# A change to a kernel

A Trainium2 kernel in Tile for eight cores. Each change is traced through the code before it is run; then its result is given, and at the end why.

## The inputs

From the reference program:

~~~python
kernel_name = 'mk_flamingo_gated_d1_seqx_r4_e72141'
~~~

The reference program's inputs, by name, type and shape, before any split over the cores:

~~~text
x: bfloat16 [8, 512, 256]
ctx_512: bfloat16 [8, 1601, 128]
g_xattn: bfloat16 [1]
g_ffn: bfloat16 [1]
L0_xattn_Wk: bfloat16 [256, 256]
L0_xattn_bk: bfloat16 [256]
L0_xattn_Wq: bfloat16 [256, 256]
L0_xattn_bq: bfloat16 [256]
L0_xattn_Wv: bfloat16 [256, 256]
L0_xattn_bv: bfloat16 [256]
L0_xattn_Wck: bfloat16 [128, 256]
L0_xattn_bck: bfloat16 [256]
L0_xattn_Wcq: bfloat16 [256, 256]
L0_xattn_bcq: bfloat16 [256]
L0_xattn_Wcv: bfloat16 [128, 256]
L0_xattn_bcv: bfloat16 [256]
L0_xattn_Wp: bfloat16 [256, 256]
L0_xattn_bp: bfloat16 [256]
L0_ffn_router_W: bfloat16 [2, 256, 6]
L0_ffn_router_b: bfloat16 [2, 6]
L0_ffn_gate_bias: bfloat16 [2, 6]
L0_ffn_exp_Wup: bfloat16 [6, 256, 256]
L0_ffn_exp_bup: bfloat16 [6, 256]
L0_ffn_exp_Wg: bfloat16 [6, 256, 256]
L0_ffn_exp_bg: bfloat16 [6, 256]
L0_ffn_exp_Wdown: bfloat16 [6, 256, 256]
L0_ffn_exp_bdown: bfloat16 [6, 256]
L0_ffn_share_Wup: bfloat16 [256, 512]
L0_ffn_share_bup: bfloat16 [512]
L0_ffn_share_Wg: bfloat16 [256, 256]
L0_ffn_share_bg: bfloat16 [256]
L0_ffn_share_Wdown: bfloat16 [256, 256]
L0_ffn_share_bdown: bfloat16 [256]
L0_ffn_norm_w: bfloat16 [2, 256]
~~~

## The kernel

This version passes the check below. Parts that the changes do not touch are left out, as marked.

~~~python
import concourse.bass as bass
from concourse import mybir
BF = mybir.dt.bfloat16
F32 = mybir.dt.float32
I32 = mybir.dt.int32
H16 = mybir.dt.float16
F32R = mybir.dt.float32r
AF = mybir.ActivationFunctionType
OP = mybir.AluOpType
AX = mybir.AxisListType
PSUM = bass.MemoryType.PSUM
T = 512
NK = 1601
NKT = 13
SAFE2 = (60.0 / 0.25) ** 2
H = 16
E = 6
def input_shard_spec():
    b = ("core_a", "core_b", "hbm")
    return {"x": (b, None, None), "ctx_512": (b, None, None)}
def kernel(tc, ins, outs):
    nc = tc.nc
    out = outs[0]
    ctxs = []
    def pool(**kw):
        c = tc.tile_pool(**kw)
        p = c.__enter__()
        ctxs.append(c)
        return p
    cst = pool(name="cst", bufs=1)
    wrk = pool(name="wrk", bufs=2)
    pp = pool(name="pp", bufs=5)
    ps_a = pool(name="ps_a", bufs=2, space=PSUM)
    ps_m = pool(name="ps_m", bufs=2, space=PSUM)
    ps_s_ctx = tc.tile_pool(name="ps_s", bufs=2, space=PSUM)
    ps_s = ps_s_ctx.__enter__()
    def mm_tile(shape, dt=F32):
        return ps_m.tile(shape, dt, name="mm", tag="mm")
    ident = cst.tile([128, 128], BF, name="ident")
# ... lines 40 to 42 left out
    rows1 = cst.tile([8, 128], BF, name="rows1")
    ctx_sb = cst.tile([128, NKT, 128], BF, name="ctx_sb")
    nc.vector.memset(ctx_sb[:, 12, :], 0.0)
    identh = cst.tile([128, 128], H16, name="identh")
# ... lines 47 to 49 left out
    ones_r = cst.tile([1, 128], H16, name="ones_r")
    nc.vector.memset(ones_r[:], 1.0)
    zfull = cst.tile([128, 512], BF, name="zfull")
    nc.gpsimd.memset(zfull[:], 0.0)
    zrow = cst.tile([1, 512], BF, name="zrow")
    nc.vector.memset(zrow[:], 0.0)
    blk = cst.tile([128, 8], F32, name="blk")
    nc.vector.tensor_reduce(blk[:], ident[:].rearrange("p (a b) -> p a b", b=16), op=OP.add, axis=AX.X)
    blkw = cst.tile([128, 216], BF, name="blkw")
    nc.gpsimd.memset(blkw[:], 0.0)
    ones32 = cst.tile([32, 128], BF, name="ones32")
    nc.vector.memset(ones32[:], 1.0)
    x_sb = cst.tile([128, 4, 256], BF, name="x_sb")
# ... lines 63 to 65 left out
    def load_w(name, rows=256, cols=256, eng=None):
        t = cst.tile([128, rows // 128, cols], BF, name="w_" + name)
        (eng or nc.sync).dma_start(out=t[:], in_=ins[name][:, :].rearrange("(c p) n -> p c n", p=128))
        return t
# ... lines 70 to 84 left out
    rows2 = cst.tile([34, 128], BF, name="rows2")
# ... lines 86 to 92 left out
    bprow = cst.tile([1, 256], BF, name="bprow")
    ld(out=bprow[:], in_=ins["L0_xattn_bp"][:].unsqueeze(0))
    bdn = cst.tile([8, 256], BF, name="bdn")
# ... lines 96 to 98 left out
    gts = cst.tile([128, 2], BF, name="gts")
    ld(out=gts[:, 0:1], in_=ins["g_xattn"][:].partition_broadcast(128))
    ld(out=gts[:, 1:2], in_=ins["g_ffn"][:].partition_broadcast(128))
    rbb = cst.tile([128, 2, 2, 6], BF, name="rbb")
    ld(out=rbb[:, :, 0, :], in_=ins["L0_ffn_router_b"][:, :].partition_broadcast(128))
    ld(out=rbb[:, :, 1, :], in_=ins["L0_ffn_gate_bias"][:, :].partition_broadcast(128))
    nwb = cst.tile([128, 2, 256], BF, name="nwb")
    ld(out=nwb[:], in_=ins["L0_ffn_norm_w"][:, :].partition_broadcast(128))
    rw = cst.tile([128, 2, 2, 6], BF, name="rw")
    ld(out=rw[:], in_=ins["L0_ffn_router_W"][:, :, :].rearrange("j (c p) e -> p j c e", p=128))
    pt = mm_tile([128, 16], BF)
    nc.tensor.transpose(pt[:, 0:8], rows1[:], ident[0:8, 0:8])
    bqk = cst.tile([128, 8], F32, name="bqk")
    nc.vector.tensor_copy(bqk[:], pt[:, 0:8])
    mhalf = cst.tile([128, 2], F32, name="mhalf")
    nc.gpsimd.memset(mhalf[:], -0.5)
    def rsqrt(dst, src, n, tag):
# ... lines 116 to 118 left out
        hb = wrk.tile([128, n], F32, name="rs_h", tag="rs_h" + tag)
        nc.vector.tensor_scalar(hb[:], src, -0.5, None, op0=OP.mult)
        i = wrk.tile([128, n], I32, name="rs_i", tag="rs_i" + tag)
# ... lines 122 to 124 left out
        for it in range(2):
            t = wrk.tile([128, n], F32, name="rs_t", tag="rs_t" + tag)
            nc.vector.tensor_tensor(t[:], y, y, op=OP.mult)
            nc.vector.tensor_tensor(t[:], t[:], hb[:], op=OP.mult)
            o = dst if it == 1 else wrk.tile([128, n], F32, name="rs_y", tag="rs_y" + tag)[:]
            nc.vector.scalar_tensor_tensor(o, t[:], 1.5, y, op0=OP.add, op1=OP.mult)
            y = o
    def layernorm(dsts, srcs, tag, zero=None):
        n = len(srcs)
        mv = wrk.tile([128, n, 2], F32, name="ln_mv", tag="ln_mv" + tag)
        for i in range(n):
            st = wrk.tile([128, 6], F32, name="ln_st", tag="ln_st")
            nc.vector.bn_stats(st[:], srcs[i])
            nc.vector.bn_aggr(mv[:, i, :], st[:])
        ve = wrk.tile([128, n], F32, name="ln_ve", tag="ln_ve" + tag)
# ... lines 140 to 143 left out
        r = wrk.tile([128, n], F32, name="ln_r", tag="ln_r" + tag)
# ... lines 145 to 147 left out
    xn = cst.tile([128, 4, 256], H16, name="xn")
    xnT = cst.tile([128, 2, T], H16, name="xnT")
    def ln_half(ch, eng):
        ts = range(2 * ch, 2 * ch + 2)
        layernorm([xn[:, t, :] for t in ts], [x_sb[:, t, :] for t in ts], "a")
        ptx = mm_tile([128, 2, 256], H16)
        for c in range(2):
            for u, t in enumerate(ts):
                nc.tensor.transpose(ptx[:, c, 128 * u:128 * u + 128], xn[:, t, 128 * c:128 * c + 128], identh[:])
        eng(xnT[:, :, 256 * ch:256 * ch + 256], ptx[:])
    ctxT = cst.tile([128, NKT * 128], BF, name="ctxT")
    def ctx_t(q, eng):
        n = 4 if q < 3 else 1
        ptx = mm_tile([128, 512], BF)
        for t in range(n):
            nc.tensor.transpose(ptx[:, 128 * t:128 * t + 128], ctx_sb[:, 4 * q + t, :], ident[:])
        eng(ctxT[:, 512 * q:512 * q + 128 * n], ptx[:, 0:128 * n])
    ctx_t(0, nc.scalar.copy)
    ln_half(0, nc.vector.tensor_copy)
    identf = cst.tile([128, 128], F32, name="identf")
    nc.gpsimd.tensor_copy(identf[:], identh[:])
    nc.gpsimd.tensor_copy(blkw[:, 104:112], blk[:])
    def vec_bias(dst, src, col):
        nc.vector.tensor_scalar(dst, src, bqk[:, col:col + 1], None, op0=OP.add)
    def act_bias(dst, src, col):
        nc.scalar.activation(dst, src, AF.Identity, bias=bqk[:, col:col + 1])
    qz = {k: [cst.tile([128, 2, 8, 256], H16, name=f"qz{k}{G}", tag=f"qz{k}{G}") for G in range(2)] for k in "sc"}
    kT = {"s": [cst.tile([128, T], H16, name=f"kT{G}") for G in range(2)],
          "c": [cst.tile([128, NKT * 128], H16, name=f"ckT{G}") for G in range(2)]}
    for G in range(2):
        nc.gpsimd.memset(kT["c"][G][:, NK:], 0.0)
    vS = cst.tile([128, 4, H, 17], H16, name="vS")
    vC = cst.tile([128, NKT, H, 17], H16, name="vC")
    nc.gpsimd.memset(vS[:, :, :, 16], 1.0)
    nc.gpsimd.memset(vC[:, :, :, 16], 1.0)
    qraw = {k: [cst.tile([128, T], H16, name=f"q{k}{G}") for G in range(2)] for k in "sc"}
    def proj_x(w, G, ch, bi, dst, evac=None):
        p = mm_tile([128, 256])
        for c in range(2):
            nc.tensor.matmul(p[:], w[:, c, 128 * G:128 * G + 128], xnT[:, c, 256 * ch:256 * ch + 256],
                             start=(c == 0), stop=(c == 1))
        (evac or vec_bias)(dst[:, 256 * ch:256 * ch + 256], p[:], bi + G)
    def proj_q(kind, G, ch, evac=None):
        w, bi = (wq, 0) if kind == "s" else (wcq, 2)
        proj_x(w, G, ch, bi, qraw[kind][G], evac)
    def mask_q(kind, G, ch, heads):
        for h in heads:
            nc.vector.tensor_scalar(qz[kind][G][:, ch, h, :], qraw[kind][G][:, 256 * ch:256 * ch + 256],
                                    blk[:, h:h + 1], None, op0=OP.mult)
    def proj_k(G, ch, evac=None):
        proj_x(wk, G, ch, 4, kT["s"][G], evac)
    def proj_ck(G, q, evac=None):
        n = 512 if q < 3 else NK - 1536
        p = mm_tile([128, 512])
        nc.tensor.matmul(p[:, 0:n], wck[:, 0, 128 * G:128 * G + 128], ctxT[:, 512 * q:512 * q + n], start=True, stop=True)
        (evac or vec_bias)(kT["c"][G][:, 512 * q:512 * q + n], p[:, 0:n], 6 + G)
    def proj_vs(ch):
        t = 2 * ch
        p = mm_tile([128, 2, 256])
        for u in range(2):
            for c in range(2):
                nc.tensor.matmul(p[:, u, :], xnT[:, c, 128 * (t + u):128 * (t + u) + 128], wv[:, c, :],
                                 start=(c == 0), stop=(c == 1))
        nc.vector.tensor_copy(vS[:, t:t + 2, :, 0:16], p[:].rearrange("p t (h d) -> p t h d", d=16))
    def proj_vc(t):
        m = min(2, NKT - t)
        p = mm_tile([128, 2, 256])
        for u in range(m):
            nc.tensor.matmul(p[:, u, :], ctxT[:, 128 * (t + u):128 * (t + u) + 128], wcv[:, 0, :], start=True, stop=True)
        nc.vector.tensor_copy(vC[:, t:t + m, :, 0:16], p[:, 0:m, :].rearrange("p t (h d) -> p t h d", d=16))
# ... lines 218 to 232 left out
    def need_pv(kind, kt):
        if kind == "c" and kt % 2 == 0:
            proj_vc(kt)
        elif kind == "s" and kt == 0:
            proj_vs(0)
    flag_i = cst.tile([1, 1], I32, name="flag_i")
    flag_v = []
    def phase_a_fill():
# ... lines 241 to 270 left out
        yield
        pieces = [qraw["s"][0][:], qraw["s"][1][:], qraw["c"][0][:], qraw["c"][1][:], kT["s"][0][:], kT["s"][1][:]]
        for q in range(4):
            n = 512 if q < 3 else NK - 1536
            for G in range(2):
                pieces.append(kT["c"][G][:, 512 * q:512 * q + n])
        npc = len(pieces)
        pn = mm_tile([8 * npc, 512])
        sqs = {}
        masks = [(k, G, hs) for k in "cs" for G in range(2) for hs in (range(4), range(4, 8))]
        for i in range(npc + 2):
            if i < npc:
                sq = wrk.tile([128, 512], BF, name="sq", tag="sq", bufs=3)
                n = pieces[i].shape[-1]
                nc.vector.tensor_tensor(sq[:, 0:n], pieces[i], pieces[i], op=OP.mult)
                sqs[i] = (sq, n)
            if i < len(masks):
                mask_q(masks[i][0], masks[i][1], 1, masks[i][2])
            if i >= 2:
                sq, n = sqs.pop(i - 2)
                o = 8 * (i - 2)
                nc.tensor.matmul(pn[:, 0:n], blkw[:, 104 - o:104 - o + 8 * npc], sq[:, 0:n], start=(i == 2),
                                 stop=(i == npc + 1), skip_group_check=True)
            yield
        nm = wrk.tile([8 * npc, 1], F32, name="nm", tag="nm", bufs=1)
        nc.vector.tensor_reduce(nm[:], pn[:], op=OP.max, axis=AX.X)
        yield
        yield
        p = mm_tile([1, 8 * npc])
        nc.tensor.matmul(p[:], nm[:], identf[0:8 * npc, 0:8 * npc], start=True, stop=True)
        yield
        row = wrk.tile([1, 14, 8], F32, name="nrow", tag="nrow", bufs=1)
        nc.vector.tensor_copy(row[:, 0:npc, :].rearrange("p a b -> p (a b)"), p[:])
        for i in (8, 10, 12):
            nc.vector.tensor_tensor(row[:, 6:8, :], row[:, 6:8, :], row[:, i:i + 2, :], op=OP.max)
        nc.vector.tensor_tensor(row[:, 0:4, :], row[:, 0:4, :], row[:, 4:8, :], op=OP.mult)
        f1 = wrk.tile([1, 2], BF, name="f1", tag="f1", bufs=1)
        f2 = wrk.tile([1, 1], F32, name="f2", tag="f2", bufs=1)
        nc.vector.tensor_reduce(f2[:], row[:, 0:4, :], op=OP.max, axis=AX.XY)
        nc.vector.tensor_scalar(f2[:], f2[:], SAFE2, None, op0=OP.is_le)
        nc.vector.tensor_scalar(f1[:, 0:1], f2[:], -1.0, 1.0, op0=OP.mult, op1=OP.add)
        nc.vector.tensor_copy(flag_i[:], f1[:, 0:1])
        yield
        yield
        yield
        ET = mybir.EngineType
        with tc.manual_schedule(engines={ET.PE, ET.DVE, ET.Activation}):
            flag_v.append(nc.values_load(flag_i[0:1, 0:1], min_val=0, max_val=1))
            nc.vector.tensor_copy(rwf[:], rw[:])
            nc.scalar.activation(bfh[:], bff[:], AF.Copy, scale=0.5)
        yield
    bff = cst.tile([128, 34], F32, name="bff")
    bfh = cst.tile([128, 34], F32, name="bfh")
    brow = cst.tile([1, 256], H16, name="brow")
    tg = cst.tile([128, 2], F32, name="tg")
    rwf = cst.tile([128, 2, 2, 6], F32R, name="rwf")
    def ffn_prep():
        pt = mm_tile([128, 64], BF)
        nc.tensor.transpose(pt[:, 0:34], rows2[:], ident[0:34, 0:34])
        nc.vector.tensor_copy(bff[:], pt[:, 0:34])
        nc.scalar.activation(tg[:], gts[:], AF.Tanh)
        yield
        bvs = cst.tile([128, 2], H16, name="bvs")
        nc.vector.tensor_tensor(bvs[:], bff[:, 30:32], bff[:, 32:34], op=OP.add)
        pb = mm_tile([1, 256])
        for c in range(2):
            nc.tensor.matmul(pb[:], bvs[:, c:c + 1], wp[:, c, :], start=(c == 0), stop=(c == 1))
        nc.vector.tensor_tensor(brow[:], pb[:], bprow[:], op=OP.add)
        yield
    def tile_r(name, cols=256):
        return cst.tile([128, 2, cols], F32R, name="w_" + name)
    def load_r(t, name, e=None):
        src = ins[name][:, :] if e is None else ins[name][e, :, :]
        nc.gpsimd.tensor_copy(t[0:1, 0, 0:1], kT["c"][0][0:1, 0:1])
        nc.gpsimd.dma_start(out=t[:], in_=src.rearrange("(c p) n -> p c n", p=128))
    swup = tile_r("swup", 512)
    swg = tile_r("swg")
    swd = tile_r("swd")
    swdh = tile_r("swdh")
    ew = {}
    for n in ("Wup", "Wg", "Wdown"):
        ew[n] = [cst.tile([128, 2, 256], F32R, name=f"e{n}{e}") for e in range(E)]
    sel = cst.tile([8, 8, 128], H16, name="sel")
    def weight_loads():
        load_r(swup, "L0_ffn_share_Wup")
        yield
        load_r(swg, "L0_ffn_share_Wg")
        yield
        load_r(swd, "L0_ffn_share_Wdown")
        yield
        for e in range(E):
            for n in ("Wup", "Wg", "Wdown"):
                load_r(ew[n][e], "L0_ffn_exp_" + n, e)
                yield
            if e == 0:
                nc.gpsimd.tensor_scalar(swdh[:], swd[:].bitcast(F32), 0.5, None, op0=OP.mult)
                nc.gpsimd.memset(sel[:], 0.0)
                nc.gpsimd.affine_select(out=sel[:], in_=sel[:], compare_op=OP.not_equal, fill=1.0, base=0,
                                        pattern=[[-1, 8], [0, 128]], channel_multiplier=1)
                yield
    every = cst.tile([128, 8, 512], BF, name="every")
    def attention(chs, ys, mT=None, first=False, last_acc=None, deferred=None):
        W, nt = 256, 2
        items = []
        for ch in chs:
# ... lines 376 to 381 left out
            for g in range(4):
                for bi, b in enumerate(blocks):
                    items.append((ch, g, bi == 0, bi == len(blocks) - 1, *b))
        n0 = 15
        scs, accs = {}, {}
        def scores(i):
            ch, g, b0, b1, kind, kt, qs, w = items[i]
            q0 = 256 * ch
            G, hb = g // 2, 4 * (g % 2)
            sc = ps_s.tile([128, 4, 256], F32, name="sc", tag="sc")
            kk = kT[kind][G][:, 128 * kt:128 * kt + 128]
            qq = qz[kind][G][:, ch, :, qs - q0:qs - q0 + w]
            if mT is None:
                for j in range(0, 4, 2):
                    nc.tensor.matmul(sc[:, j:j + 2, 0:w], kk, qq[:, hb + j:hb + j + 2, :], start=True, stop=True)
            else:
                for j in range(4):
                    r = 16 * (kind == "c") + 4 * g + j
                    mrow = wrk.tile([32, 256], BF, name="mrow", tag="mrow")
                    nc.vector.tensor_scalar(mrow[:, 0:w], mT[:, qs:qs + w], identf[0:32, r:r + 1], None, op0=OP.mult)
                    nc.tensor.matmul(sc[:, j, 0:w], kk, qq[:, hb + j, :], start=True, stop=False)
                    nc.tensor.matmul(sc[:, j, 0:w], ones32[:], mrow[:, 0:w], start=False, stop=True)
            scs[i] = sc
        def exps(i):
            ch, g, b0, b1, kind, kt, qs, w = items[i]
            q0 = 256 * ch
            sc = scs.pop(i)
            p = pp.tile([128, 4, 256], BF, name="p", tag="p")
            nc.scalar.activation(p[:, :, 0:w], sc[:, :, 0:w], AF.Exp, scale=0.25)
            if kind == "s" and kt * 128 >= q0:
                nc.gpsimd.affine_select(out=p[:, :, 0:128], in_=p[:, :, 0:128],
                                        pattern=[[0, 4], [1, 128]], base=0, channel_multiplier=-1,
                                        compare_op=OP.is_ge, fill=0.0)
            return p
        def pv(i, p):
            ch, g, b0, b1, kind, kt, qs, w = items[i]
            q0 = 256 * ch
            if b0 and last_acc is not None and g == 3:
                accs[ch, g] = last_acc
            elif b0:
                at = ps_a.tile([128, 512], F32, name="acc", tag="acc")
# ... lines 423 to 425 left out
            if b0:
                nc.tensor.matmul(at[:, 0:ncol], zrow[:, 0:128], zrow[:, 0:ncol],
                                 start=True, stop=False, skip_group_check=True)
            acc = at[:, 0:ncol].rearrange("p (a b c d) -> p a b c d", a=nt, b=2, c=4)
            rows = 65 if (kind == "c" and kt == 12) else 128
            v = vS if kind == "s" else vC
            for j in range(4):
                for u in range(w // 128):
                    qt = (qs - q0) // 128 + u
                    nc.tensor.matmul(acc[:, qt, 0 if kind == "s" else 1, j, :],
                                     p[0:rows, j, 128 * u:128 * u + 128],
                                     v[0:rows, kt, 4 * g + j, :],
                                     start=False, stop=False, skip_group_check=True)
            y = ys[ch]
            def finish():
                rc = wrk.tile([128, nt * 8], F32, name="rc", tag="rc")
                af = acc.rearrange("p a b c d -> p (a b c) d")
                with tc.high_priority():
                    nc.vector.reciprocal(rc[:], af[:, :, 16])
                ym = wrk.tile([128, nt, 2, 64], F32, name="ym", tag="ym")
                with tc.high_priority():
                    nc.vector.tensor_tensor(ym[:].rearrange("p a b (c d) -> p (a b c) d", d=16), af[:, :, 0:16],
                                            rc[:].unsqueeze(2).to_broadcast([128, nt * 8, 16]), op=OP.mult)
                nc.gpsimd.tensor_tensor(y[:, :, 64 * g:64 * g + 64], ym[:, :, 0, :], ym[:, :, 1, :], op=OP.add)
            if b1:
# ... lines 451 to 455 left out
        def prep(fn, i):
            if first and 0 <= i < n0:
                fn(items[i][4], items[i][5])
# ... lines 459 to 464 left out
        for i in range(len(items)):
# ... lines 466 to 473 left out
            yield
        pv(len(items) - 1, last)
    def row_max():
        mT = cst.tile([32, T], BF, name="mT")
        for qt in range(4):
            m = wrk.tile([128, 32], F32, name="mx", tag="mx", bufs=1)
            for h in range(16):
                G = h // 8
                lq = {k: qz[k][G][:, qt // 2, h % 8, 128 * (qt % 2):128 * (qt % 2) + 128] for k in "sc"}
                n = 128 * qt + 128
                sc = ps_s.tile([128, 4, 256], F32, name="sc", tag="sc")
                s1 = sc[:].rearrange("p a b -> p (a b)")
                nc.tensor.matmul(s1[:, 0:n], lq["s"], kT["s"][G][:, 0:n], start=True, stop=True)
                st = wrk.tile([128, 512], F32, name="mst", tag="yz", bufs=1)
                nc.vector.tensor_copy(st[:, 0:n], s1[:, 0:n])
                nc.gpsimd.affine_select(out=st[:, n - 128:n], in_=st[:, n - 128:n], pattern=[[-1, 128]], base=0,
                                        channel_multiplier=1, compare_op=OP.is_ge, fill=-3.0e38)
                nc.vector.tensor_reduce(m[:, h:h + 1], st[:, 0:n], op=OP.max, axis=AX.X)
                mc = wrk.tile([128, 4], F32, name="mxc", tag="mxc")
                for q in range(4):
                    nq = 512 if q < 3 else NK - 1536
                    if q % 2 == 0:
                        sc = ps_s.tile([128, 4, 256], F32, name="sc", tag="sc")
                        s1 = sc[:].rearrange("p a b -> p (a b)")
                    o = 512 * (q % 2)
                    nc.tensor.matmul(s1[:, o:o + nq], lq["c"], kT["c"][G][:, 512 * q:512 * q + nq], start=True, stop=True)
                    nc.vector.tensor_reduce(mc[:, q:q + 1], s1[:, o:o + nq], op=OP.max, axis=AX.X)
                nc.vector.tensor_reduce(m[:, 16 + h:17 + h], mc[:], op=OP.max, axis=AX.X)
            mb = wrk.tile([128, 32], BF, name="mxb", tag="mxb", bufs=1)
            nc.vector.tensor_scalar(mb[:], m[:], -1.0, None, op0=OP.mult)
            pm = mm_tile([32, 128], BF)
            nc.tensor.transpose(pm[:], mb[:], ident[:])
            nc.vector.tensor_copy(mT[:, 128 * qt:128 * qt + 128], pm[:])
        return mT
    def attn_post(q0, y, res, tail, zero=None):
        W, nt = 256, 2
        yT = wrk.tile([128, 2, W], H16, name="yT", tag="yT")
        pty = mm_tile([128, 2, W], H16)
        for u in range(nt):
            for c in range(2):
# ... lines 514 to 517 left out
        x1 = wrk.tile([128, nt, 256], F32, name="x1", tag="x1")
        for u in range(nt):
            po = mm_tile([128, 256])
            for c in range(2):
                nc.tensor.matmul(po[:], yT[:, c, 128 * u:128 * u + 128], wp[:, c, :], start=(c == 0), stop=False)
            nc.tensor.matmul(po[:], ones_r[:], brow[:], start=False, stop=True)
            nc.vector.scalar_tensor_tensor(x1[:, u, :], po[:], tg[:, 0:1], x_sb[:, q0 // 128 + u, :],
                                           op0=OP.mult, op1=OP.add)
        yield
        xf = wrk.tile([128, nt, 256], F32, name="xf", tag="xf")
        layernorm([xf[:, u, :] for u in range(nt)], [x1[:, u, :] for u in range(nt)], "b" if tail else "m", zero)
        res.append((x1, xf))
        for _ in range(4):
            yield
    def to_T(xf, W):
        nt = W // 128
        xfT = wrk.tile([128, 2, W], F32R, name="xfT", tag="xfT", bufs=1)
        xfR = wrk.tile([128, 2, W], F32R, name="xfR", tag="xfR", bufs=1)
        ptx = mm_tile([128, 2, W])
        for u in range(nt):
            for c in range(2):
                nc.tensor.transpose(ptx[:, c, 128 * u:128 * u + 128], xf[:, u, 128 * c:128 * c + 128], identf[:])
        nc.vector.tensor_copy(xfR[:], ptx[:])
        nc.vector.tensor_tensor(xfT[:], ptx[:], xfR[:].bitcast(F32), op=OP.subtract)
        return xfT, xfR
    def ffn(x1, xf, q0, W, ob, tail, gate_tile=None):
        nt = W // 128
        for j in range(2):
            hbs, hws, pgts, avs = {}, {}, {}, {}
            wT = wrk.tile([8, W], H16, name="wT", tag="wT")
            wB = wrk.tile([128, E, W], H16, name="wB", tag="wB", bufs=1)
            wb = wrk.tile([128, nt, 8], H16, name="wb", tag="wb")
            z = ps_a.tile([128, nt, 256], F32, name="z", tag="acc")
            nc.tensor.matmul(z[:].rearrange("p a b -> p (a b)"), zrow[:, 0:128], zrow[:, 0:nt * 256],
                             start=True, stop=False, skip_group_check=True)
            if tail:
                for _ in range(8 if j == 0 else 6):
                    nc.tensor.matmul(z[:].rearrange("p a b -> p (a b)"), zfull[:, 0:128], zfull[:], start=False, stop=False,
                                     skip_group_check=True)
            xfT, xfR = to_T(xf, W)
            yield
            yield
            yield
            def router():
                pg = mm_tile([128, nt, 8])
                for u in range(nt):
                    for i in range(4):
                        xs, c = (xfR, xfT)[i // 2], i % 2
                        nc.tensor.matmul(pg[:, u, 0:6], xs[:, c, 128 * u:128 * u + 128], rwf[:, j, c, :],
                                         start=(i == 0), stop=(i == 3))
                gb = wrk.tile([128, nt, 2, 8], F32, name="gb", tag="gb")
                nc.vector.memset(gb[:, :, :, 6:8], -1e30)
                nc.vector.tensor_tensor(gb[:, :, 0, 0:6], pg[:, :, 0:6],
                                        rbb[:, j, 0, :].unsqueeze(1).to_broadcast([128, nt, 6]), op=OP.add)
                nc.vector.tensor_tensor(gb[:, :, 1, 0:6], gb[:, :, 0, 0:6],
                                        rbb[:, j, 1, :].unsqueeze(1).to_broadcast([128, nt, 6]), op=OP.add)
                m8 = wrk.tile([128, nt, 8], F32, name="m8", tag="m8")
                selw = wrk.tile([128, nt, 6], F32, name="selw", tag="selw")
                gm = wrk.tile([128, nt, 6], F32, name="gm", tag="gm")
                sm = wrk.tile([128, nt], F32, name="sm", tag="sm")
                for u in range(nt):
                    nc.vector.max(m8[:, u, :], gb[:, u, 1, :])
                for u in range(nt):
                    nc.vector.tensor_scalar(selw[:, u, :], gb[:, u, 1, 0:6], m8[:, u, 1:2], 0.5, op0=OP.is_ge, op1=OP.mult)
                nc.vector.tensor_tensor(gm[:], selw[:], gb[:, :, 0, 0:6], op=OP.mult)
                nc.vector.tensor_reduce(sm[:], gm[:], op=OP.add, axis=AX.X)
                nc.vector.tensor_tensor(gm[:], gb[:, :, 0, 0:6], sm[:].unsqueeze(2).to_broadcast([128, nt, 6]), op=OP.subtract)
                nc.scalar.activation(gm[:], gm[:], AF.Tanh)
                nc.vector.scalar_tensor_tensor(wb[:, :, 0:6], gm[:], 1.0, selw[:], op0=OP.add, op1=OP.mult)
                nc.vector.memset(wb[:, :, 6:8], 1.0)
            def router_t():
                ptw = mm_tile([8, W], H16)
                for u in range(nt):
                    nc.tensor.transpose(ptw[:, 128 * u:128 * u + 128], wb[:, u, :], identh[:])
                nc.vector.tensor_copy(wT[:], ptw[:])
            def spread(e):
                pw = mm_tile([128, 2, W])
                for u in range(2):
                    nc.tensor.matmul(pw[:, u, :], sel[:, e + u, :], wT[:], start=True, stop=True)
                if tail:
                    nc.scalar.copy(wB[:, e:e + 2, :], pw[:])
                else:
                    nc.vector.tensor_scalar(wB[:, e:e + 2, :], pw[:], 0.5, None, op0=OP.mult)
            def bias_down():
                for u in range(nt):
                    nc.tensor.matmul(z[:, u, :], wT[:, 128 * u:128 * u + 128], bdn[:], start=False, stop=False,
                                     skip_group_check=True)
            def wsel(e):
                if e < E:
                    return (lambda hc, ic: ew["Wup"][e][:, hc, 128 * ic:128 * ic + 128],
                            lambda ic, jc: ew["Wg"][e][:, ic, 128 * jc:128 * jc + 128],
                            lambda ic: ew["Wdown"][e][:, ic, :], 2 * e, 12 + 2 * e)
                q = e - E
                return (lambda hc, ic: swup[:, hc, 256 * q + 128 * ic:256 * q + 128 * ic + 128],
                        lambda ic, jc: swg[:, ic, 128 * jc:128 * jc + 128],
                        lambda ic: (swd if tail else swdh)[:, ic, :], 24 + 2 * q, 28)
            def up_(e):
                up, gw, dn, bu, bg = wsel(e)
                ph = mm_tile([128, 2, W])[:]
                for ic in range(2):
                    for hc in range(2):
                        nc.tensor.matmul(ph[:, ic, :], up(hc, ic), xfR[:, hc, :], start=(hc == 0), stop=(hc == 1))
                hb = wrk.tile([128, 2, W], F32R, name="hb", tag="hb", bufs=4)
                for ic in range(2):
                    if tail and (e >= E or ic == 1):
                        nc.scalar.activation(hb[:, ic, :], ph[:, ic, :], AF.Identity, bias=bff[:, bu + ic:bu + ic + 1])
                    else:
                        nc.vector.tensor_scalar(hb[:, ic, :], ph[:, ic, :], bff[:, bu + ic:bu + ic + 1], None, op0=OP.add)
                hbs[e] = hb
            def hw_(e):
                hb = hbs[e]
                hw = (pp.tile([128, 2, W], F32, name="hw", tag="p") if tail else
                      wrk.tile([128, 2, W], F32, name="gh", tag="gh", bufs=2))
                nc.gpsimd.tensor_tensor(hw[:], hb[:].bitcast(F32), wB[:, e, :].unsqueeze(1).to_broadcast([128, 2, W]),
                                        op=OP.mult)
                hws[e] = hw
            def gate_(e):
                up, gw, dn, bu, bg = wsel(e)
                hb = hbs.pop(e)
                pgt = gate_tile() if tail else mm_tile([128, 2, W])[:]
                for jc in range(2):
                    for ic in range(2):
                        nc.tensor.matmul(pgt[:, jc, :], gw(ic, jc), hb[:, ic, :], start=(ic == 0), stop=(ic == 1))
                sg = (pp.tile([128, 2, W], F32, name="sgt", tag="p") if tail else
                      wrk.tile([128, 2, W], F32, name="sg", tag="sg", bufs=2))
                av = wrk.tile([128, 2, W], F32R, name="av", tag="av", bufs=3)
                if tail:
                    for jc in range(2):
                        nc.scalar.activation(sg[:, jc, :], pgt[:, jc, :], AF.Silu, bias=bff[:, bg + jc:bg + jc + 1])
                    nc.vector.tensor_tensor(av[:], sg[:], hws.pop(e)[:] if e < E else hb[:].bitcast(F32), op=OP.mult)
                else:
                    hw = hws.pop(e) if e < E else wrk.tile([128, 2, W], F32, name="gh", tag="gh", bufs=2)
                    hsrc = hw[:] if e < E else hb[:].bitcast(F32)
                    for jc in range(2):
                        nc.scalar.activation(sg[:, jc, :], pgt[:, jc, :], AF.Tanh, bias=bfh[:, bg + jc:bg + jc + 1], scale=0.5)
                        nc.vector.scalar_tensor_tensor(hw[:, jc, :], pgt[:, jc, :], bff[:, bg + jc:bg + jc + 1],
                                                       hsrc[:, jc, :], op0=OP.add, op1=OP.mult)
                    nc.vector.scalar_tensor_tensor(av[:], sg[:], 1.0, hw[:], op0=OP.add, op1=OP.mult)
                avs[e] = av
            def down_(e):
                up, gw, dn, bu, bg = wsel(e)
                av = avs.pop(e)
                for u in range(nt):
                    for ic in range(2):
                        nc.tensor.matmul(z[:, u, :], av[:, ic, 128 * u:128 * u + 128], dn(ic), start=False,
                                         stop=False, skip_group_check=True)
            plan = ("U6 U7 R G6 G7 U0 D6 W D7 P0 H0 P2 U1 H1 P4 G0 U2 H2 G1 U3 H3 D0 G2 U4 H4 D1 G3 U5 H5 D2 G4 D3 G5 D4 B D5" if tail else
                    "U6 R - G6 U7 - - G7 - W P0 D6 U0 H0 P2 - U1 H1 D7 G0 P4 U2 H2 G1 - U3 H3 D0 G2 - U4 H4 D1 G3 - U5 H5 D2 G4 - D3 G5 - B D4 - - - D5")
            zb = z[:].rearrange("p a b -> p (a b)")
            def warm_():
                nc.tensor.matmul(zb, zfull[:, 0:128], zfull[:], start=False, stop=False, skip_group_check=True)
            for op in plan.split():
                n = int(op[1:]) if len(op) > 1 else 0
                {"U": lambda: up_(n), "G": lambda: gate_(n), "D": lambda: down_(n), "R": router, "W": router_t,
                 "P": lambda: spread(n), "B": bias_down, "X": warm_, "H": lambda: hw_(n), "-": lambda: None}[op[0]]()
                if op[0] != "H":
                    yield
            yz = wrk.tile([128, nt, 256], F32, name="yz", tag="yz", bufs=1)
            mv = wrk.tile([128, nt, 2], F32, name="rm_mv", tag="rm_mv")
            for u in range(nt):
                nc.vector.tensor_tensor(yz[:, u, :], z[:, u, :], xf[:, u, :], op=OP.add)
                st = wrk.tile([128, 6], F32, name="rm_st", tag="rm_st")
                nc.vector.bn_stats(st[:], yz[:, u, :])
                nc.vector.bn_aggr(mv[:, u, :], st[:])
            ms = wrk.tile([128, nt], F32, name="ms", tag="ms")
            nc.vector.tensor_tensor(ms[:], mv[:, :, 0], mv[:, :, 0], op=OP.mult)
            nc.vector.scalar_tensor_tensor(ms[:], ms[:], 1e-6, mv[:, :, 1], op0=OP.add, op1=OP.add)
            r = wrk.tile([128, nt], F32, name="rm_r", tag="rm_r")
            rsqrt(r[:], ms[:], nt, "c" if tail else "m")
            xf = wrk.tile([128, nt, 256], F32, name="xf2", tag=f"xf2{j}", bufs=1)
            for u in range(nt):
                nc.vector.scalar_tensor_tensor(xf[:, u, :], yz[:, u, :], r[:, u:u + 1], nwb[:, j, :],
                                               op0=OP.mult, op1=OP.mult)
            for _ in range(7):
                yield
        for u in range(nt):
            nc.vector.scalar_tensor_tensor(ob[:, 256 * u:256 * u + 256], xf[:, u, :], tg[:, 1:2], x1[:, u, :],
                                           op0=OP.mult, op1=OP.add)
    def gather(ob, q0, W):
        nt = W // 128
        ev = (cst.tile([128, 8, 512], BF, name="every0", tag="qzc0") if q0 == 0 else every)[:]
        with tc.collective(replica_groups=[list(range(8))], shared_outs=[ev], sems=1) as cc:
            (recv,) = cc.sems
            cc.remote_dma_broadcast_einops(ev, ob[:], remote_sem=recv, repeat="R p f -> S p R f")
            cc.wait_inc(recv, 16, acquire=[ev])
        for b in range(8):
            nc.sync.dma_start(out=out[b, q0:q0 + W, :].rearrange("(u p) c -> p u c", p=128),
                              in_=ev[:, b, :].rearrange("p (u c) -> p u c", c=256))
    def weave(main, *fills):
        fills = [[g, ratio, -ratio * start] for g, ratio, start in fills]
        for _ in main:
            for f in fills:
                if f[0] is None:
                    continue
                f[2] += f[1]
                while f[2] >= 1.0 and f[0] is not None:
                    f[2] -= 1.0
                    try:
                        next(f[0])
                    except StopIteration:
                        f[0] = None
        for f in fills:
            if f[0] is not None:
                for _ in f[0]:
                    pass
    def chain(*gs):
        for g in gs:
            yield from g
    r = []
    obs = [cst.tile([128, 512], BF, name=f"ob{i}") for i in range(2)]
    y0 = cst.tile([128, 2, 256], H16, name="y0")
    y1 = cst.tile([128, 2, 256], H16, name="y1")
    def post_ffn():
        yield
        yield from attn_post(0, y0, r, False)
        yield from ffn(r[0][0], r[0][1], 0, 256, obs[0], False)
    PE, POOL = mybir.EngineType.PE, mybir.EngineType.Pool
    fin = []
    ys = [y0, y1]
    with tc.manual_schedule(engines={PE}):
        weave(attention([0, 1], ys, first=True, deferred=fin), (ffn_prep(), 0.2, 30), (phase_a_fill(), 0.8, 6),
              (weight_loads(), 0.6, 3), (post_ffn(), 1.8, 61))
    with tc.If(flag_v[0] > 0, preferred_fallthrough_block=True):
        mT = row_max()
        for _ in attention([0], ys, mT):
            pass
        rs = []
        for _ in attn_post(0, y0, rs, True):
            pass
        for _ in ffn(rs[0][0], rs[0][1], 0, 256, obs[0], True,
                     lambda: ps_s.tile([128, 4, 256], F32, name="sc", tag="sc")[:, 0:2, :]):
            pass
        for _ in attention([1], ys, mT, last_acc=fin[1]):
            pass
    warm = wrk.tile([128, 1], F32, name="warm", tag="warm", bufs=1)
    nc.scalar.activation(warm[:], obs[0][:, 0:1], AF.Silu, scale=0.0)
    ps_s_ctx.__exit__(None, None, None)
    ps_t = pool(name="ps_t", bufs=4, space=PSUM, reuse_waits="tile")
    with tc.manual_schedule(engines={PE, POOL}):
        fin[0]()
        for _ in attn_post(256, y1, r, True, warm[:, 0:1]):
            pass
        for i, _ in enumerate(ffn(r[1][0], r[1][1], 256, 256, obs[1], True,
                                 lambda: ps_t.tile([128, 2, 256], F32, name="gt", tag="gt")[:])):
            if i == 46:
                gather(obs[0], 0, 256)
    gather(obs[1], 256, 256)
    for c in reversed(ctxs):
        c.__exit__(None, None, None)
~~~

## The check

Each version is built for the chip and then run in the instruction-level simulator with its race detector on. The run must end, and the outputs must be finite and agree with the reference within bounds. A version can fail by a data race, a semaphore race, a deadlock, NaN or inf, wrong values, a read of memory that it has not written, or a refusal by the build. The simulator fills memory that was never written with NaN and refuses most reads of bytes that still belong to an earlier tile. Tile gives a tile its slot at its first write; tiles of one tag take their slots in the order in which the code first writes them, while other ready work may be reordered; a deadlock over slots is found when the kernel is built.

## Change 1, to the kernel above

~~~diff
--- before.py
+++ after.py
@@ -317,17 +317,21 @@
         with tc.manual_schedule(engines={ET.PE, ET.DVE, ET.Activation}):
             flag_v.append(nc.values_load(flag_i[0:1, 0:1], min_val=0, max_val=1))
             nc.vector.tensor_copy(rwf[:], rw[:])
-            nc.scalar.activation(bfh[:], bff[:], AF.Copy, scale=0.5)
+            nc.scalar.activation(tgc[:], tg[:], AF.Copy)
         yield
     bff = cst.tile([128, 34], F32, name="bff")
-    bfh = cst.tile([128, 34], F32, name="bfh")
+    bfb = cst.tile([128, 34], BF, name="bfb")
+    bgc = cst.tile([128, 16], F32, name="bgc")
+    bgh = cst.tile([128, 16], F32, name="bgh")
     brow = cst.tile([1, 256], H16, name="brow")
     tg = cst.tile([128, 2], F32, name="tg")
+    tgc = cst.tile([128, 2], F32, name="tgc")
     rwf = cst.tile([128, 2, 2, 6], F32R, name="rwf")
     def ffn_prep():
         pt = mm_tile([128, 64], BF)
         nc.tensor.transpose(pt[:, 0:34], rows2[:], ident[0:34, 0:34])
         nc.vector.tensor_copy(bff[:], pt[:, 0:34])
+        nc.vector.tensor_copy(bfb[:], pt[:, 0:34])
         nc.scalar.activation(tg[:], gts[:], AF.Tanh)
         yield
         bvs = cst.tile([128, 2], H16, name="bvs")
@@ -344,22 +348,20 @@
         nc.gpsimd.tensor_copy(t[0:1, 0, 0:1], kT["c"][0][0:1, 0:1])
         nc.gpsimd.dma_start(out=t[:], in_=src.rearrange("(c p) n -> p c n", p=128))
     swup = tile_r("swup", 512)
-    swg = tile_r("swg")
+    wfu = [tile_r(f"wfu{e}") for e in range(E + 2)]
     swd = tile_r("swd")
     swdh = tile_r("swdh")
     ew = {}
-    for n in ("Wup", "Wg", "Wdown"):
+    for n in ("Wup", "Wdown"):
         ew[n] = [cst.tile([128, 2, 256], F32R, name=f"e{n}{e}") for e in range(E)]
     sel = cst.tile([8, 8, 128], H16, name="sel")
     def weight_loads():
         load_r(swup, "L0_ffn_share_Wup")
         yield
-        load_r(swg, "L0_ffn_share_Wg")
-        yield
         load_r(swd, "L0_ffn_share_Wdown")
         yield
         for e in range(E):
-            for n in ("Wup", "Wg", "Wdown"):
+            for n in ("Wup", "Wdown"):
                 load_r(ew[n][e], "L0_ffn_exp_" + n, e)
                 yield
             if e == 0:
@@ -368,6 +370,46 @@
                 nc.gpsimd.affine_select(out=sel[:], in_=sel[:], compare_op=OP.not_equal, fill=1.0, base=0,
                                         pattern=[[-1, 8], [0, 128]], channel_multiplier=1)
                 yield
+    def fuse_weights():
+        def load_b(tag, src):
+            t = wrk.tile([128, 2, 256], BF, name=tag, tag=tag, bufs=1 if tag == "wsg" else 2)
+            nc.gpsimd.tensor_copy(t[0:1, 0, 0:1], kT["c"][0][0:1, 0:1])
+            nc.sync.dma_start(out=t[:], in_=src.rearrange("(c p) n -> p c n", p=128))
+            return t
+        sg_b = load_b("wsg", ins["L0_ffn_share_Wg"][:, :])
+        order = [E, E + 1] + list(range(E))
+        def pair(e):
+            if e < E:
+                return (load_b("wub", ins["L0_ffn_exp_Wup"][e, :, :]), load_b("wgb", ins["L0_ffn_exp_Wg"][e, :, :]))
+            return (load_b("wub", ins["L0_ffn_share_Wup"][:, 256 * (e - E):256 * (e - E) + 256]), sg_b)
+        nxt = pair(order[0])
+        for k, e in enumerate(order):
+            wub, wgb = nxt
+            bu, bg = (2 * e, 12 + 2 * e) if e < E else (24 + 2 * (e - E), 28)
+            if k + 1 < len(order):
+                nxt = pair(order[k + 1])
+            ptw = mm_tile([128, 2, 256], BF)
+            for ic in range(2):
+                for hc in range(2):
+                    nc.tensor.transpose(ptw[:, ic, 128 * hc:128 * hc + 128], wub[:, hc, 128 * ic:128 * ic + 128], ident[:])
+            wuT = wrk.tile([128, 2, 256], BF, name="wuT", tag="wuT", bufs=1)
+            nc.vector.tensor_copy(wuT[:], ptw[:])
+            yield
+            pb = mm_tile([128, 2])
+            for jc in range(2):
+                for ic in range(2):
+                    nc.tensor.matmul(pb[:, jc:jc + 1], wgb[:, ic, 128 * jc:128 * jc + 128], bfb[:, bu + ic:bu + ic + 1],
+                                     start=(ic == 0), stop=(ic == 1))
+            nc.vector.tensor_tensor(bgc[:, 2 * e:2 * e + 2], pb[:], bff[:, bg:bg + 2], op=OP.add)
+            nc.vector.tensor_scalar(bgh[:, 2 * e:2 * e + 2], bgc[:, 2 * e:2 * e + 2], 0.5, None, op0=OP.mult)
+            yield
+            pw = mm_tile([128, 2, 256])
+            for hc in range(2):
+                for ic in range(2):
+                    nc.tensor.matmul(pw[:, hc, :], wuT[:, ic, 128 * hc:128 * hc + 128], wgb[:, ic, :],
+                                     start=(ic == 0), stop=(ic == 1))
+            nc.vector.tensor_copy(wfu[e][:], pw[:])
+            yield
     every = cst.tile([128, 8, 512], BF, name="every")
     def attention(chs, ys, mT=None, first=False, last_acc=None, deferred=None):
         W, nt = 256, 2
@@ -543,7 +585,7 @@
     def ffn(x1, xf, q0, W, ob, tail, gate_tile=None):
         nt = W // 128
         for j in range(2):
-            hbs, hws, pgts, avs = {}, {}, {}, {}
+            hws, sgs, avs = {}, {}, {}
             wT = wrk.tile([8, W], H16, name="wT", tag="wT")
             wB = wrk.tile([128, E, W], H16, name="wB", tag="wB", bufs=1)
             wb = wrk.tile([128, nt, 8], H16, name="wb", tag="wb")
@@ -605,72 +647,71 @@
             def wsel(e):
                 if e < E:
                     return (lambda hc, ic: ew["Wup"][e][:, hc, 128 * ic:128 * ic + 128],
-                            lambda ic, jc: ew["Wg"][e][:, ic, 128 * jc:128 * jc + 128],
-                            lambda ic: ew["Wdown"][e][:, ic, :], 2 * e, 12 + 2 * e)
+                            lambda ic: ew["Wdown"][e][:, ic, :], 2 * e)
                 q = e - E
                 return (lambda hc, ic: swup[:, hc, 256 * q + 128 * ic:256 * q + 128 * ic + 128],
-                        lambda ic, jc: swg[:, ic, 128 * jc:128 * jc + 128],
-                        lambda ic: (swd if tail else swdh)[:, ic, :], 24 + 2 * q, 28)
+                        lambda ic: (swd if tail else swdh)[:, ic, :], 24 + 2 * q)
             def up_(e):
-                up, gw, dn, bu, bg = wsel(e)
+                up, dn, bu = wsel(e)
                 ph = mm_tile([128, 2, W])[:]
                 for ic in range(2):
                     for hc in range(2):
                         nc.tensor.matmul(ph[:, ic, :], up(hc, ic), xfR[:, hc, :], start=(hc == 0), stop=(hc == 1))
-                hb = wrk.tile([128, 2, W], F32R, name="hb", tag="hb", bufs=4)
+                hw = wrk.tile([128, 2, W], F32, name="gh", tag="gh", bufs=3)
                 for ic in range(2):
-                    if tail and (e >= E or ic == 1):
-                        nc.scalar.activation(hb[:, ic, :], ph[:, ic, :], AF.Identity, bias=bff[:, bu + ic:bu + ic + 1])
+                    b = bff[:, bu + ic:bu + ic + 1]
+                    if e < E:
+                        nc.vector.scalar_tensor_tensor(hw[:, ic, :], ph[:, ic, :], b, wB[:, e, :], op0=OP.add, op1=OP.mult)
+                    elif tail:
+                        nc.scalar.activation(hw[:, ic, :], ph[:, ic, :], AF.Identity, bias=b)
                     else:
-                        nc.vector.tensor_scalar(hb[:, ic, :], ph[:, ic, :], bff[:, bu + ic:bu + ic + 1], None, op0=OP.add)
-                hbs[e] = hb
-            def hw_(e):
-                hb = hbs[e]
-                hw = (pp.tile([128, 2, W], F32, name="hw", tag="p") if tail else
-                      wrk.tile([128, 2, W], F32, name="gh", tag="gh", bufs=2))
-                nc.gpsimd.tensor_tensor(hw[:], hb[:].bitcast(F32), wB[:, e, :].unsqueeze(1).to_broadcast([128, 2, W]),
-                                        op=OP.mult)
+                        nc.vector.tensor_scalar(hw[:, ic, :], ph[:, ic, :], b, None, op0=OP.add)
                 hws[e] = hw
             def gate_(e):
-                up, gw, dn, bu, bg = wsel(e)
-                hb = hbs.pop(e)
                 pgt = gate_tile() if tail else mm_tile([128, 2, W])[:]
                 for jc in range(2):
-                    for ic in range(2):
-                        nc.tensor.matmul(pgt[:, jc, :], gw(ic, jc), hb[:, ic, :], start=(ic == 0), stop=(ic == 1))
+                    for hc in range(2):
+                        nc.tensor.matmul(pgt[:, jc, :], wfu[e][:, hc, 128 * jc:128 * jc + 128], xfR[:, hc, :],
+                                         start=(hc == 0), stop=(hc == 1))
                 sg = (pp.tile([128, 2, W], F32, name="sgt", tag="p") if tail else
                       wrk.tile([128, 2, W], F32, name="sg", tag="sg", bufs=2))
+                for jc in range(2):
+                    c = 2 * e + jc
+                    if tail:
+                        nc.scalar.activation(sg[:, jc, :], pgt[:, jc, :], AF.Silu, bias=bgc[:, c:c + 1])
+                    else:
+                        nc.scalar.activation(sg[:, jc, :], pgt[:, jc, :], AF.Tanh, bias=bgh[:, c:c + 1], scale=0.5)
+                sgs[e] = (sg, pgt)
+            def act_(e):
+                sg, pgt = sgs.pop(e)
+                hw = hws.pop(e)
                 av = wrk.tile([128, 2, W], F32R, name="av", tag="av", bufs=3)
                 if tail:
+                    (nc.gpsimd if e in (7, 1, 3) else nc.vector).tensor_tensor(av[:], sg[:], hw[:], op=OP.mult)
+                else:
                     for jc in range(2):
-                        nc.scalar.activation(sg[:, jc, :], pgt[:, jc, :], AF.Silu, bias=bff[:, bg + jc:bg + jc + 1])
-                    nc.vector.tensor_tensor(av[:], sg[:], hws.pop(e)[:] if e < E else hb[:].bitcast(F32), op=OP.mult)
-                else:
-                    hw = hws.pop(e) if e < E else wrk.tile([128, 2, W], F32, name="gh", tag="gh", bufs=2)
-                    hsrc = hw[:] if e < E else hb[:].bitcast(F32)
-                    for jc in range(2):
-                        nc.scalar.activation(sg[:, jc, :], pgt[:, jc, :], AF.Tanh, bias=bfh[:, bg + jc:bg + jc + 1], scale=0.5)
-                        nc.vector.scalar_tensor_tensor(hw[:, jc, :], pgt[:, jc, :], bff[:, bg + jc:bg + jc + 1],
-                                                       hsrc[:, jc, :], op0=OP.add, op1=OP.mult)
+                        c = 2 * e + jc
+                        nc.vector.scalar_tensor_tensor(hw[:, jc, :], pgt[:, jc, :], bgc[:, c:c + 1], hw[:, jc, :],
+                                                       op0=OP.add, op1=OP.mult)
                     nc.vector.scalar_tensor_tensor(av[:], sg[:], 1.0, hw[:], op0=OP.add, op1=OP.mult)
                 avs[e] = av
             def down_(e):
-                up, gw, dn, bu, bg = wsel(e)
+                up, dn, bu = wsel(e)
                 av = avs.pop(e)
                 for u in range(nt):
                     for ic in range(2):
                         nc.tensor.matmul(z[:, u, :], av[:, ic, 128 * u:128 * u + 128], dn(ic), start=False,
                                          stop=False, skip_group_check=True)
-            plan = ("U6 U7 R G6 G7 U0 D6 W D7 P0 H0 P2 U1 H1 P4 G0 U2 H2 G1 U3 H3 D0 G2 U4 H4 D1 G3 U5 H5 D2 G4 D3 G5 D4 B D5" if tail else
-                    "U6 R - G6 U7 - - G7 - W P0 D6 U0 H0 P2 - U1 H1 D7 G0 P4 U2 H2 G1 - U3 H3 D0 G2 - U4 H4 D1 G3 - U5 H5 D2 G4 - D3 G5 - B D4 - - - D5")
+            plan = ("U6 G6 A6 R U7 G7 A7 G0 W D6 P0 U0 A0 G1 P2 U1 A1 D7 P4 G2 U2 A2 D0 G3 U3 A3 D1 G4 U4 A4 D2 G5 U5 A5 D3 B D4 D5" if tail else
+                    "U6 R G6 A6 U7 - W G7 A7 - P0 D6 - P2 U0 G0 A0 D7 P4 U1 G1 A1 - U2 G2 A2 D0 - U3 G3 A3 D1 - U4 G4 A4 D2 - U5 G5 A5 D3 - B - D4 - - D5")
             zb = z[:].rearrange("p a b -> p (a b)")
             def warm_():
                 nc.tensor.matmul(zb, zfull[:, 0:128], zfull[:], start=False, stop=False, skip_group_check=True)
             for op in plan.split():
                 n = int(op[1:]) if len(op) > 1 else 0
                 {"U": lambda: up_(n), "G": lambda: gate_(n), "D": lambda: down_(n), "R": router, "W": router_t,
-                 "P": lambda: spread(n), "B": bias_down, "X": warm_, "H": lambda: hw_(n), "-": lambda: None}[op[0]]()
-                if op[0] != "H":
+                 "P": lambda: spread(n), "B": bias_down, "X": warm_, "A": lambda: act_(n), "-": lambda: None}[op[0]]()
+                if op[0] != "A":
                     yield
             yz = wrk.tile([128, nt, 256], F32, name="yz", tag="yz", bufs=1)
             mv = wrk.tile([128, nt, 2], F32, name="rm_mv", tag="rm_mv")
@@ -691,7 +732,7 @@
             for _ in range(7):
                 yield
         for u in range(nt):
-            nc.vector.scalar_tensor_tensor(ob[:, 256 * u:256 * u + 256], xf[:, u, :], tg[:, 1:2], x1[:, u, :],
+            nc.vector.scalar_tensor_tensor(ob[:, 256 * u:256 * u + 256], xf[:, u, :], tgc[:, 1:2], x1[:, u, :],
                                            op0=OP.mult, op1=OP.add)
     def gather(ob, q0, W):
         nt = W // 128
@@ -735,8 +776,8 @@
     fin = []
     ys = [y0, y1]
     with tc.manual_schedule(engines={PE}):
-        weave(attention([0, 1], ys, first=True, deferred=fin), (ffn_prep(), 0.2, 30), (phase_a_fill(), 0.8, 6),
-              (weight_loads(), 0.6, 3), (post_ffn(), 1.8, 61))
+        weave(attention([0, 1], ys, first=True, deferred=fin), (phase_a_fill(), 0.8, 6),
+              (weight_loads(), 0.6, 3), (chain(ffn_prep(), fuse_weights()), 0.5, 18), (post_ffn(), 1.8, 61))
     with tc.If(flag_v[0] > 0, preferred_fallthrough_block=True):
         mT = row_max()
         for _ in attention([0], ys, mT):
@@ -759,7 +800,7 @@
             pass
         for i, _ in enumerate(ffn(r[1][0], r[1][1], 256, 256, obs[1], True,
                                  lambda: ps_t.tile([128, 2, 256], F32, name="gt", tag="gt")[:])):
-            if i == 46:
+            if i == 40:
                 gather(obs[0], 0, 256)
     gather(obs[1], 256, 256)
     for c in reversed(ctxs):
~~~

### Trace

1. Hunks in diff order.
- `phase_a_fill`: the ACT op in the manual block now writes `tgc` from `tg`, not `bfh` from `bff`.
- Constants: `bfh` goes; `bfb`, `bgc`, `bgh`, `tgc` come; `ffn_prep` also writes `bfb`.
- Weights: `swg` and the six `ew["Wg"]` tiles go; eight `wfu` tiles come; `weight_loads` is shorter.
- `fuse_weights`: new tags `wsg`, `wub`, `wgb`, `wuT` in `wrk`; three tiles of tag `mm` per expert.
- `ffn`: tag `hb` goes, `gh` has 3 bufs, `gate_` multiplies `wfu` by `xfR`, `act_` is split off, plans change.
- `ob` is scaled by `tgc`; the fills of `weave` are re-timed; the first gather moves from i 46 to 40.

2. Algebra. Is the fused weight laid out correctly? `wub[:, hc, 128 * ic:...]` is transposed into `ptw[:, ic, 128 * hc:...]`, so `wuT` has i on partitions and h along the row. `pw[:, hc, :]` sums over `ic` of `wuT[...].T @ wgb[:, ic, :]`, which is Wup·Wg with h on partitions, as `gate_` uses it. `pb` is Wg.T·bu, and `bff[:, bg:bg + 2]` is added. The non-tail product (1+tanh(g/2))·g·hw takes its half from `spread` for e < 6 and from `swdh` for 6 and 7. The tail uses Silu with unhalved weights. The values agree with the former computation.

3. Is `wfu[e]` written before it is read in code order? The chain starts from -9 and gains 0.5 a trip, so its calls fall on trips 20, 22, 24 and on. `ffn_prep` has two yields; `wfu` of the k-th expert is written in call 5+3k: 6 on trip 28, 7 on 34, 0 on 40, 5 on 70. `post_ffn` starts on trip 62 at 1.8 calls a trip, so by trip 70 it has had 16 calls. G6 meets a tile written on trip 28; G5 lies near the end of the plan, after trip 70. The order holds.

4. Is `tg` written before the new ACT read? `ffn_prep` writes it on trip 20. `phase_a_fill` gains 0.8 from -4.8 and has more than 20 visible yields before its manual block, so that block is past trip 30 whatever the left-out yields add. `tgc` precedes the `ob` write as well. `bfb` is written before `fuse_weights` begins, by the chain. This closes.

5. Slots and PE order. `pn` holds one of the two `mm` slots over many yields. Each fuse step writes one `mm` tile and evacuates it in the same step, so the other slot from the free pool suffices. Between G6 and A6 the gate tile keeps a slot, but A6 needs only earlier PE work (U6, G6) and ACT. `av` with 3 bufs in the tail: A7, A0, A1 live, then D7; A0, A1, A2, then D0; finally 3, 4, 5. `gh` is read in the A that follows its U. `wub` of k+1 needs k-1's transposes, which are earlier on PE. No cycle appears.

6. Operands. The `scalar_tensor_tensor` in `up_` reads one tensor from PSUM, one from SBUF. GpSimd's `av` multiply reads only SBUF. `load_b` uses `nc.sync`, which cannot cast; `load_w` likewise takes weights into BF on sync, and nothing printed gives these inputs another dtype. PSUM: ps_a 2, ps_m 2, ps_s 4 banks, eight in all, unchanged. The gather at i = 40 comes after `obs[0]` is written, and `every0` still takes its slot by tag `qzc0`.

7. SBUF growth per partition. `wfu` +16384, `swg` -2048, `ew["Wg"]` -12288: +2048. New `wrk` tags: `wsg` 1024, `wub` 2048, `wgb` 2048, `wuT` 1024: +6144. `hb` -8192, `gh` +2048. Small constants, padded to 32 bytes: 96+64+64+32-160 = +96. Net +2144 bytes. Does it fit?

8. The `cst` total before, in bytes: `ident` to `x_sb` 9184; the seven attention weights 6144; `rows2` to `mhalf` 2528; `xn`, `xnT`, `ctxT`, `identf` 7936; `qz` 32768; `kT` 8704; `vS`, `vC`, `qraw` 13344; `flag_i`, `bff`, `bfh`, `brow`, `tg`, `rwf`, `bvs` 1024; shared weights 10240; `ew` 36864; `sel` and `every` 10240; `obs`, `y0`, `y1`, `mT` 5120. Sum 144096. `pp` adds 10240: 154336.

9. The `wrk` total before. Large tags: `sq` 3072, `mrow` 1024, `ym` 2048, `yz` 2048, `yT` 2048, `x1` 4096, `xf` 4096, `xfT` and `xfR` 4096, `wT` 1024, `wB` 3072, `hb` 8192, `gh` 4096, `sg` 4096, `av` 6144, `xf2` 4096; with `nm`, `nrow`, `rc`, `wb` and the `mx` tags about 54176. Small two-buffer tags at 64 bytes or more: four `rs_` tiles for each of a, b, m, c, if each of these makes them, 1024; visible `ln_` tags 640; router and norm statistics with `f1`, `f2`, `warm` 1056. Sum about 56896.

10. Together about 211232 bytes before, not counting tiles on left-out lines (layernorm, rsqrt, phase_a_fill), which can only add. The Trainium skill's SBUF page gives 224 KiB less 16 KiB of descriptor scratch, about 208 KiB or 212992 bytes. The old version fits with about 1.7 KiB to spare. The new one comes to about 213376, some 400 bytes over. The margin is thin: it rests on 32-byte padding and on the approximate limit.

11. Weighing. Values, write order, slots and operand rules all close. What remains is space: a growth of 2144 bytes against a visible slack below that. It would be met first, when the pools are placed, on every schedule. The forecast is a refusal by the build for lack of SBUF, with real doubt because the excess is a few hundred bytes. If it does fit, the riskiest new access is G5's read of `wfu[5]`, closed by the chain's call on trip 70.

Verdict before the run: the build refuses it (chance of passing: 45 in 100).

### Result

The version passed the check.

## Why change 1 passed

A near version read memory that it had not written, or went out of bounds:

~~~text
concourse.bass_interp.WorkerFailure: Worker process crashed during simulation: 1 (exit code 1), 2 (exit code 1), 3 (exit code 1), 4 (exit code 1), 5 (exit code 1), 6 (exit code 1), 7 (exit code 1), 8 (exit code 1)
Worker 1 raised RuntimeError: Attempt to read data for sbuf tensor bfb_242 (id: 58) accessed memory that's uninitialized
(The other workers' errors are in this exception's `raised`, and on stderr.)
~~~

From that version to this one:

~~~diff
--- before.py
+++ after.py
@@ -777,6 +777,6 @@
     ys = [y0, y1]
     with tc.manual_schedule(engines={PE}):
-        weave(attention([0, 1], ys, first=True, deferred=fin), (ffn_prep(), 0.2, 30), (phase_a_fill(), 0.8, 6),
-              (weight_loads(), 0.6, 3), (fuse_weights(), 0.5, 22), (post_ffn(), 1.8, 61))
+        weave(attention([0, 1], ys, first=True, deferred=fin), (phase_a_fill(), 0.8, 6),
+              (weight_loads(), 0.6, 3), (chain(ffn_prep(), fuse_weights()), 0.5, 18), (post_ffn(), 1.8, 61))
     with tc.If(flag_v[0] > 0, preferred_fallthrough_block=True):
         mT = row_max()
~~~

The easiest place to break is the read of `bfb` in `fuse_weights`: `nc.tensor.matmul(pb[:, jc:jc + 1], ..., bfb[:, bu + ic:bu + ic + 1], ...)`. Its only writer is `nc.vector.tensor_copy(bfb[:], pt[:, 0:34])` in `ffn_prep`. A read that the code issues before any write has no write to wait for.

`(chain(ffn_prep(), fuse_weights()), 0.5, 18)` keeps it right. The counter starts at -9, so calls fall on trips 20, 22, 24 and 26. `bfb` and `bff` are written in the first call, and the `pb` step of `fuse_weights` reads them in the fourth. A `chain` keeps this order at any ratio.

The near version had two separate fills. `(ffn_prep(), 0.2, 30)` starts at -6 and makes its first call on trip 35. `(fuse_weights(), 0.5, 22)` starts at -11, makes its first on trip 24, and reads `bfb` in its second, on trip 26. The message, "sbuf tensor bfb_242 ... uninitialized", names that tensor; the matmul is its only reader, since `bfb` is new in the change and the left-out lines are untouched.

Later reads hold too. `wfu[5]` is written on trip 70, by the end of which `post_ffn` has had only 16 calls, and the drain after the main loop takes the chain before `post_ffn`. The deciding order comes from the code, and the uninitialised-read rule from the message. A simulator pass settles nothing about the chip.

The trace in hindsight. Step 10 went wrong, and step 11 rested on it. It set a sum of 213376 against 212992 and took 384 bytes as a refusal. The visible arithmetic and the growth of 2144 recount correctly, but the limit is only "≈208 KiB" on the Trainium skill's SBUF page, so it cannot decide so small an excess.

Step 10 also said left-out tiles "can only add". Yet the sum already held inferred terms: the weights' 6144 bytes, and step 9's `rs_` sets for a and b. The only printed call is `rsqrt(r[:], ms[:], nt, "c" if tail else "m")`. Without the two inferred sets, 512 bytes go and the sum is 212864, under the 212992 it was set against. Whether a term or the limit is off is not shown; the pass shows only that the build accepted the allocation. The page's "≈" and the printed call gave reason, before the run, not to put refusal first.

Steps 3 and 4 closed the real risk correctly. The second risk named, `wfu[5]`, is in the passing version and is ordered.

To carry over. When generator fills are re-timed in a weave, compute the trip of each new buffer's first write and first read, or see that a chain fixes the order. Do not forecast a refusal from a few hundred bytes over an approximate limit when part of the sum is inferred.
